# A change to a kernel

A Trainium2 kernel in raw Bass. Each change is traced through the code before it is run; then its result is given, and at the end why.

## The inputs

From the reference program:

~~~python
kernel_name = 'mk_recurrent_d1_jaxref_r8_78caa7'
~~~

The reference program's inputs, by name, type and shape:

~~~text
L0_attn_hidden_states: float32 [2, 1024, 512]
L0_attn_in_proj_w: float32 [10304, 512]
L0_attn_conv_weight: float32 [6144, 4]
L0_attn_conv_bias: float32 [6144]
L0_attn_dt_bias: float32 [64]
L0_attn_A_log: float32 [64]
L0_attn_D: float32 [64]
L0_attn_norm_weight: float32 [4096]
L0_attn_out_proj_w: float32 [512, 4096]
L0_ffn_lora_A: float32 [8, 16, 512]
L0_ffn_lora_B: float32 [8, 512, 16]
L0_ffn_W: float32 [512, 512]
L0_ffn_bias: float32 [512]
L0_ffn_lora_weights: float32 [8]
~~~

## The kernel

This version passes the check below. Parts that the changes do not touch are left out, as marked.

~~~python
from contextlib import ExitStack
import concourse.bass as bass
from concourse import mybir
F32 = mybir.dt.float32
F32R = mybir.dt.float32r
ALU = mybir.AluOpType
ACT = mybir.ActivationFunctionType
P = 128
BATCH, SEQ, DM = 2, 1024, 512
HEADS, HD, NS, GROUPS, TAPS = 64, 64, 128, 8, 4
INNER = HEADS * HD
GC = INNER // GROUPS
GH = HEADS // GROUPS
CONV = INNER + 2 * GROUPS * NS
KT = DM // P
XT = GC // P
MT = XT + 2
BLK = 512
NCH = SEQ // P
CPB = BLK // P
NBLK = SEQ // BLK
# ... lines 22 to 24 left out
A_LOG_MAX = 88.7
EXP_ZERO = -200.0
# ... lines 27 to 35 stand in the diff
        self.engine, self.passed = engine, {}
    def wait_ge(self, sem, n):
        if n > self.passed.get(sem.name, 0):
            self.passed[sem.name] = n
            self.engine.wait_ge(sem, n)
# ... lines 41 to 44 left out
def inner(i):
    return (NCH - 1) * (i // NCH) + min(i % NCH, NCH - 2) + 1
# ... lines 47 to 53 stand in the diff
    return (1, 0, 3, 2, 5, 4) if nb == NB // 2 else tuple(range(MT))
def conv_no(nb, m):
    return nb * MT + tile_order(nb).index(m)
def conv_early(i):
    nb, r = i // CPB + 1, i % CPB
    return nb * MT + 2 * r - 1 if r and nb < NB else None
# ... lines 60 to 64 left out
def tile_of(k):
    nb, at = divmod(k, MT)
    m = tile_order(nb)[at]
    g, blk = nb // NBLK % GROUPS, nb % NBLK
    return nb, m, blk, g * MT + m
def finished(i):
    u = i - DRAIN
    return u // (NCH * GROUPS) * NCH + u % NCH if u >= 0 and group(u) % GROUPS == GROUPS - 1 else None
# ... lines 73 to 76 left out
def build(nc, hidden, w_in_t, conv_w, conv_b, dt_bias, a_log, d_skip, norm_w, w_out_t,
          lora_a, lora_b_t, w_ffn_t, ffn_bias, lora_w, out):
    ctx = ExitStack()
    with ctx:
# ... lines 81 to 88 left out
        ffn_d = nc.dram_tensor("ffn_d", [BATCH, NCH, P, DM], F32).ap()
# ... lines 90 to 95 left out
        wgate_hi = sb("wgate_hi", [P, KT, GC], F32R)
        wgate_lo = sb("wgate_lo", [P, KT, GC], F32R)
        wout_hi = sb("wout_hi", [P, XT, DM], F32R)
        wout_lo = sb("wout_lo", [P, XT, DM], F32R)
# ... lines 100 to 106 left out
        skip = sb("skip", [P, GC])
        xw = sb("xw", [P, GC])
# ... lines 109 to 112 left out
        sgate = sb("sgate", [P, CPB, CPB, P])
        cpre = [sb(f"cpre{i}", [P, GH, P]) for i in range(2)]
        ynt_hi = sb("ynt_hi", [P, XT, P], F32R)
        ynt_lo = sb("ynt_lo", [P, XT, P], F32R)
        state = [sb(f"state{i}", [NS, GC]) for i in range(2)]
        prefix_dt = sb("prefix_dt", [P, NCH, P])
        total_bc = sb("total_bc", [P, NCH * HEADS])
        io = sb("io", [P, DM])
# ... lines 121 to 141 left out
        turned_x, ps_g = bank("turned_x"), bank("ps_g")
        ps_gate, ps_out, ps_y, ps_s = bank("ps_gate"), bank("ps_out"), bank("ps_y"), bank("ps_s")
# ... lines 144 to 150 stand in the diff
            landed_stage0 landed_stage1 scaled hi_dt lo_dt hi_cx lo_cx hi_cbc lo_cbc hi_gate lo_gate
            hi_out lo_out
            mm_conv tap0 tail edge_in edge_sum taps silu
            landed_decay0 landed_decay1 landed_decay2
            landed_rows0 landed_rows1 st_rows10 st_rows11 st_rows00 st_rows01
            mm_t dtx scan last xw mm_bt b_tok mm_g M skip cpre mm_gate sgate mm_in mm_u
# ... lines 157 to 163 left out
        ffn_st = [S["ffn_st0"], S["ffn_st1"]]
        st_xn = [S["st_xn0"], S["st_xn1"], S["st_xn2"], S["st_xn3"]]
        landed_xn = [S["landed_xn0"], S["landed_xn1"]]
# ... lines 167 to 175 left out
        lora_a_sb, lora_b_sb, lora_bs_sb, bias_sb = (scratch[:, i * DM:(i + 1) * DM] for i in range(4))
        room = xc[0][:, :, :].rearrange("p m c -> p (m c)")
        ffn_raw = room[:, 0:KT * DM].rearrange("p (t c) -> p t c", t=KT)
        dt_raw = room[:, KT * DM:KT * (DM + P)].rearrange("p (t c) -> p t c", t=KT)
        def in_cols(a, n):
            return w_in_t[:, a:a + n].rearrange("(t p) c -> p t c", p=P)
        def staged(at, cols):
# ... lines 183 to 188 stand in the diff
        def gate_of(m):
            return sgate[:, :, m % CPB, :] if m // CPB % 2 == 0 else sgate[:, m % CPB, :, :]
        def turns(ps):
            return ps[:, :].rearrange("p (t c) -> p t c", t=KT)
        def chunk_cols(c):
            return slice(c * P, (c + 1) * P)
        def block_cols(c):
            return chunk_cols(c % CPB)
        RATES = [(1, 0), (1, 1), (0, 0), (0, 1)]
        def rate_rooms(q):
            b, j = RATES[q]
            if j == 0:
                return [decay[1][:, 0:BLK], decay[1][:, BLK:], decay[2][:, 0:BLK], decay[2][:, BLK:]]
            if b == 0:
# ... lines 203 to 209 stand in the diff
            return n if n < 6 else None
        block = ctx.enter_context(nc.Block())
        @block.sync
        def _(e):
            w = Waits(e)
            def norm_fetch(t):
                b, c = token(t)
                if t >= NCH:
                    w.wait_ge(S["turn_x"], t - NCH + 1)
                e.dma_start(out_sum[:, c, :], hidden[b, c * P:(c + 1) * P, :]).then_inc(landed_x[c], 16)
# ... lines 220 to 243 left out
            def rate(q, part):
                if part == 4:
                    rate_store(q)
                if part == 5:
                    rate_totals(q)
            def fetch_conv_x(g):
                at = 0 if g == 0 else 1
# ... lines 251 to 269 left out
            def fetch_out(g):
                w.wait_ge(S["hi_gate"], XT * (g + 1))
                w.wait_ge(S["lo_gate"], XT * (g + 1))
                e.dma_start(staged(0, DM), w_out_t[g % GROUPS * GC:(g % GROUPS + 1) * GC, :].rearrange(
                    "(t p) c -> p t c", p=P)).then_inc(landed_stage[0], 16)
            def fetch_decays(i):
                b, c = batch(i), i % NCH
                w.wait_ge(S["mm_in"], i - 2)
                if i in (1, 2):
                    w.wait_ge(S["mm_pt"], 3)
                    w.wait_ge(S["dstart"], 3)
                    w.wait_ge(st_rows[0, 0], 16)
                w.wait_ge(st_decays[b, c // CPB], 16)
                g = group(i) % GROUPS
                e.dma_start(decay[i % 3][:, :], decays_d[b, c, g * GH:(g + 1) * GH, :].rearrange(
                    "h i -> (h i)").partition_broadcast(P)).then_inc(landed_decay[i % 3], 16)
# ... lines 286 to 304 left out
            def reload_prefix(i):
# ... lines 306 to 312 left out
                e.dma_start(total_bc[:, c * HEADS:(c + 1) * HEADS],
                            totals_d[1, c].partition_broadcast(P)).then_inc(landed_prefix[c], 16)
            def fetch_last(f):
# ... lines 316 to 322 left out
                w.wait_ge(ffn_st[0], 16 * NCH)
                w.wait_ge(ffn_st[1], 16 * NCH)
                e.dma_start(io[:, :], ffn_d[b, c]).then_inc(S["landed_io"], 16)
                e.dma_start(x_again[:, :], hidden[b, c * P:(c + 1) * P, :]).then_inc(S["landed_io"], 16)
            def store(f):
                b, c = f // NCH, f % NCH
                w.wait_ge(S["fin2"], f + 1)
# ... lines 330 to 373 stand in the diff
                    for c in ((0, 1), (2,), (3,), ())[r]:
                        fetch_normed(blk * CPB + c)
                if i + 1 < N and (i + 1) % NCH:
                    fetch_rows(i + 1)
                if i > 0 and finished(i - 1) is not None:
                    store(finished(i - 1))
# ... lines 380 to 391 left out
            w.wait_ge(S["stored"], 16 * TOK)
# ... lines 393 to 396 left out
            for j in range(NBLK):
                w.wait_ge(st_prefix[j], 16)
                w.wait_ge(ffn_st[j], 16 * NCH)
        @block.scalar
        def _(e):
            w = Waits(e)
            def split_hi(hi, raw, tiles, done):
                for t in tiles:
# ... lines 405 to 412 stand in the diff
                                 ACT.Copy).then_inc(S["hi_gate"], 1)
            def split_conv_x(g, tiles):
                if g == 0:
                    w.wait_ge(landed_stage[0], 16)
                else:
                    w.wait_ge(landed_stage[1], 48 * g)
                    w.wait_ge(S["mm_conv"], (2 * g - 1) * MT + XT)
                split_hi(wconv_hi[:, :, 0:GC], staged(0 if g == 0 else 1, GC), tiles, S["hi_cx"])
            def split_conv_bc(g, tiles):
                w.wait_ge(landed_stage[1], 32 + 48 * g)
                if g > 0:
                    w.wait_ge(S["mm_conv"], 2 * g * MT)
                split_hi(wconv_hi[:, :, GC:], staged(1, 2 * NS), tiles, S["hi_cbc"])
            def conv(k):
                nb, m, blk, tile = tile_of(k)
                ps, acc = ps_conv[k % 2], xc[nb % 2][:, m, :]
                tap = convw_sb[:, tile, TAPS - 1:TAPS]
                w.wait_ge(S["mm_conv"], k + 1)
                if blk == 0:
                    w.wait_ge(S["edge_sum"], (TAPS - 1) * (nb // NBLK))
                    e.activation(tails[:, m, :], ps[:, BLK - TAPS + 1:], ACT.Copy).then_inc(S["tail"], 1)
                w.wait_ge(S["par"], 128)
                if nb == 0:
                    w.wait_ge(S["ffn_wh"], KT)
                    w.wait_ge(S["ffn_lo"], KT)
                elif nb == 1:
                    w.wait_ge(S["biased"], TOK)
                else:
                    w.wait_ge(S["mm_in"], CPB * (nb - 1))
                    w.wait_ge(S["skip"], CPB * (nb - 1))
                first = 0
                if blk:
                    first = TAPS - 1
                    w.wait_ge(S["edge_sum"], (TAPS - 1) * (nb // NBLK + 1))
                    for c in range(first):
                        e.activation(acc[:, c:c + 1], ps[:, c:c + 1], ACT.Identity, bias=edge[:, m, c:c + 1], scale=tap)
                e.activation(acc[:, first:], ps[:, first:], ACT.Identity, bias=convb_sb[:, tile, 0:1],
                             scale=tap).then_inc(S["tap0"], 1)
            def silu(k):
                nb, m, blk, tile = tile_of(k)
                w.wait_ge(S["taps"], taps_done(k))
                e.activation(xc[nb % 2][:, m, :], xc[nb % 2][:, m, :], ACT.Silu).then_inc(S["silu"], 1)
            def rate(q, part):
                b, j = RATES[q]
                zs, es, us, ds = rate_rooms(q)
                if part == 0:
                    w.wait_ge(S["mm_dt"], q + 1)
                    w.wait_ge(S["par"], 128)
                    if q == 2:
# ... lines 462 to 464 left out
                        w.wait_ge(st_totals[1, 0], 16)
                        w.wait_ge(st_prefix[0], 16)
# ... lines 467 to 472 stand in the diff
                    w.wait_ge(S["absz"], q + 1)
                    e.activation(es, es, ACT.Exp).then_inc(S["e"], 1)
# ... lines 475 to 483 left out
                elif part == 5:
# ... lines 485 to 488 left out
                    e.activation(prefix_dt[:, j * CPB:(j + 1) * CPB, :],
                                 ps_s[:, :].rearrange("p (c i) -> p c i", i=P), ACT.Copy).then_inc(S["pt"], 1)
            def norm_hi(t):
# ... lines 492 to 494 left out
                if t >= NCH:
                    w.wait_ge(S["mm_dt"], 1 + c // CPB)
                    w.wait_ge(st_xn[c % CPB], 32 if c < CPB else 64)
                e.activation(xn_hi[:, :, chunk_cols(c)], turns(ps), ACT.Copy).then_inc(S["hi"], 1)
            e.dma_start(loraw_sb[:, :], lora_w).then_inc(S["lora_par"], 16)
            for dst, src in [(dtb_sb[0:HEADS, :], dt_bias), (dtb_sb[HEADS:P, :], dt_bias),
                             (nega_sb[0:HEADS, :], a_log), (nega_sb[HEADS:P, :], a_log),
# ... lines 502 to 537 stand in the diff
                left = BATCH * GROUPS - 1 - g
                if 0 <= m < N and conv_late(m) is not None:
                    conv(conv_late(m))
                if 0 <= m < N and conv_late(m) is not None:
# ... lines 542 to 548 stand in the diff
                    w.wait_ge(S["mm_bt"], inner(i))
                    w.wait_ge(S["mm_u"], inner(i) - 1)
                    e.activation(b_tok[:, :], ps_g[:, 0:P], ACT.Copy).then_inc(S["b_tok"], 1)
                if u >= 0:
# ... lines 553 to 557 left out
                    e.activation(mean_square[:, u % 2:u % 2 + 1], ps_g[:, 2 * P:2 * P + 1], ACT.Identity, bias=eps[:, :],
                                 scale=1.0 / GC).then_inc(S["var2"], 1)
                if 0 <= m < N:
# ... lines 561 to 566 left out
                    e.activation(square[:, :], ps_y[:, :], ACT.Square).then_inc(S["square"], 1)
                if i < N and conv_early(i) is not None:
                    conv(conv_early(i))
# ... lines 570 to 585 stand in the diff
                    if at == 5 and left:
                        split_gate(g + 1, (2, 3))
                    if at == 0:
                        w.wait_ge(landed_stage[0], 48 + 32 * g)
                        w.wait_ge(S["par"], 128)
                        for t in range(XT):
                            tile = g % GROUPS * XT + t
                            e.activation(staged(0, DM)[:, t, :], staged(0, DM)[:, t, :], ACT.Copy,
                                         scale=normw_sb[:, tile:tile + 1]).then_inc(S["scaled"], 1)
                    if at == 2 and left:
                        split_conv_x(g + 1, range(KT))
                    if at == 4 and left:
# ... lines 598 to 607 stand in the diff
            def stats_of(t):
                b, c = token(t)
# ... lines 610 to 615 left out
                e.tensor_scalar(rstd[:, c:c + 1], mean_var[:, c, 1:2], EPS, None, ALU.add).then_inc(S["var"], 1)
# ... lines 617 to 622 left out
            def norm_lo(t):
                b, c = token(t)
                cols = chunk_cols(c)
                ps = turned[t % 2]
                w.wait_ge(S["hi"], t + 1)
                if t >= NCH:
                    w.wait_ge(S["mm_dt"], 1 + c // CPB)
                    w.wait_ge(st_xn[c % CPB], 32 if c < CPB else 64)
                e.tensor_tensor(xn_lo[:, :, cols], turns(ps), xn_hi[:, :, cols].bitcast(F32),
                                ALU.subtract).then_inc(S["lo"], 1)
            def taps(k):
                nb, m, blk, tile = tile_of(k)
                ps, acc = ps_conv[k % 2], xc[nb % 2][:, m, :]
                w.wait_ge(S["tap0"], k + 1)
                for d in range(1, TAPS):
                    w.wait_ge(S["taps"], taps_done(k - 1) + d - 1 if d > 1 else 0)
                    e.scalar_tensor_tensor(acc[:, d:], ps[:, 0:BLK - d], convw_sb[:, tile, TAPS - 1 - d:TAPS - d],
                                           acc[:, d:], ALU.mult, ALU.add).then_inc(S["taps"], 1)
            def rate(q, part):
# ... lines 642 to 654 left out
                elif part == 3:
# ... lines 656 to 659 left out
                    e.tensor_tensor(ds, ds, es, ALU.subtract).then_inc(S["dt"], 1)
                    w.wait_ge(S["dt"], 2 * q + 1)
                    e.scalar_tensor_tensor(ds, zs, 0.0, ds, ALU.max, ALU.add).then_inc(S["dt"], 1)
# ... lines 663 to 665 left out
                elif part == 4:
# ... lines 667 to 675 left out
                    e.tensor_tensor_scan(ds[heads, :], es[heads, :], zs[heads, :], 0.0, ALU.mult,
                                         ALU.add).then_inc(S["pfx"], 1)
            for s in range(STEPS):
                if s < TOK:
# ... lines 680 to 715 stand in the diff
                if 0 <= m < N and conv_late(m) is not None:
                    taps(conv_late(m))
                if i < N:
# ... lines 719 to 722 left out
                    if b == 0:
                        w.wait_ge(S["pt"], 3 + c // CPB)
# ... lines 725 to 732 left out
                    e.tensor_tensor_scan(d[:, :], d[:, :], eye8[:, :, :].rearrange("p h i -> p (h i)"), 0.0,
                                         ALU.mult, ALU.add).then_inc(S["scan"], 1)
                    if c < NCH - 1:
                        w.wait_ge(S["scan"], i + 1)
                        w.wait_ge(S["xw"], inner(i) - 1)
# ... lines 738 to 743 stand in the diff
                if 0 <= m < N:
                    w.wait_ge(S["mm_in"], m + 1)
                    w.wait_ge(S["skip"], m + 1)
                    e.tensor_tensor(ps_y[:, :], ps_y[:, :], skip[:, :], ALU.add).then_inc(S["y"], 1)
                if 0 <= m < N and cm < NCH - 1:
                    new = state[(group(m) + cm) % 2]
                    w.wait_ge(S["mm_u"], inner(m))
                    w.wait_ge(S["sdec"], decayed(m - 1) if m > 0 else 0)
                    if cm > 0:
                        e.tensor_tensor(new[:, :], ps_s[:, :], new[:, :], ALU.add).then_inc(S["state"], 1)
# ... lines 754 to 763 stand in the diff
                    e.tensor_tensor(turns(ps_y), turns(ps_y), gate_of(m), ALU.mult).then_inc(S["yg"], 1)
                if u >= 0:
# ... lines 766 to 768 left out
                    if group(u) % GROUPS == 0:
                        if batch(u) > 0:
                            w.wait_ge(S["stored"], 16 * (u % NCH + 1))
                        e.tensor_scalar(acc, ps_out[:, :], scale, None, ALU.mult).then_inc(S["osum"], 1)
                    else:
                        w.wait_ge(S["osum"], u - NCH + 1)
                        e.scalar_tensor_tensor(acc, ps_out[:, :], scale, acc, ALU.mult, ALU.add).then_inc(S["osum"], 1)
                if 0 <= m < N:
                    w.wait_ge(S["hi2"], m + 1)
                    w.wait_ge(S["mm_out"], m)
                    e.tensor_tensor(ynt_lo[:, :, :], turns(ps_y), ynt_hi[:, :, :].bitcast(F32),
                                    ALU.subtract).then_inc(S["lo2"], 1)
                if i < N and conv_early(i) is not None:
                    taps(conv_early(i))
                if i < N:
                    w.wait_ge(S["scan"], i + 1)
                    w.wait_ge(S["mm_g"], i + 1)
                    w.wait_ge(S["last"], inner(i))
# ... lines 787 to 794 stand in the diff
            def split_lo(lo, raw, hi, tiles, done):
                for t in tiles:
                    e.tensor_tensor(lo[:, t, :], raw[:, t, :], hi[:, t, :].bitcast(F32), ALU.subtract).then_inc(done, 1)
            def split_gate(g, tiles):
                for t in tiles:
                    cols = chunk_cols(t)
                    w.wait_ge(S["hi_gate"], XT * g + t + 1)
                    e.tensor_tensor(wgate_lo[:, :, cols], staged(0, GC)[:, :, cols], wgate_hi[:, :, cols].bitcast(F32),
                                    ALU.subtract).then_inc(S["lo_gate"], 1)
            def split_conv_x(g, tiles):
                for t in tiles:
                    w.wait_ge(S["hi_cx"], KT * g + t + 1)
                    split_lo(wconv_lo[:, :, 0:GC], staged(0 if g == 0 else 1, GC), wconv_hi[:, :, 0:GC], [t], S["lo_cx"])
            def split_conv_bc(g, tiles):
                for t in tiles:
                    w.wait_ge(S["hi_cbc"], KT * g + t + 1)
                    split_lo(wconv_lo[:, :, GC:], staged(1, 2 * NS), wconv_hi[:, :, GC:], [t], S["lo_cbc"])
            def split_out(g, tiles):
                for t in tiles:
                    w.wait_ge(S["hi_out"], XT * g + t + 1)
                    split_lo(wout_lo, staged(0, DM), wout_hi, [t], S["lo_out"])
            def edges(g):
                tiles = slice(g % GROUPS * MT, (g % GROUPS + 1) * MT)
                w.wait_ge(S["tail"], MT * (g + 1))
                w.wait_ge(S["tap0"], MT * (2 * g + 1))
                w.wait_ge(S["par"], 128)
                for d in range(TAPS - 1, 0, -1):
# ... lines 822 to 827 left out
                    e.tensor_tensor(edge[:, :, 0:d], edge_in[:, :, 0:d], before,
                                    ALU.add).then_inc(S["edge_sum"], 1)
# ... lines 830 to 834 left out
            def fin_multiply(f):
# ... lines 836 to 842 stand in the diff
                acc = out_sum[:, c, :]
                w.wait_ge(S["fin1"], f + 1)
                e.tensor_tensor(acc, acc, x_again[:, :], ALU.add).then_inc(S["fin2"], 1)
# ... lines 846 to 851 left out
            e.memset(eps[:, :], EPS).then_inc(S["half"], 1)
# ... lines 853 to 872 stand in the diff
                if u >= 0:
                    col = slice(u % 2, u % 2 + 1)
# ... lines 875 to 877 left out
                if i < N:
                    g, at = divmod(i, NCH)
# ... lines 880 to 897 left out
                if 0 <= m < N:
                    bm, cm, gm = batch(m), m % NCH, group(m) % GROUPS
                    w.wait_ge(S["square"], m + 1)
                    e.tensor_tensor(square[:, 0:2 * P], square[:, 0:2 * P], square[:, 2 * P:], ALU.add).then_inc(S["sum1"], 1)
                    w.wait_ge(S["sum1"], m + 1)
                    w.wait_ge(S["mm_ssq"], m)
                    e.tensor_tensor(square_sum[:, :], square[:, 0:P], square[:, P:2 * P], ALU.add).then_inc(S["sum2"], 1)
                    if cm < NCH - 2:
                        new, dec = state[(group(m) + cm) % 2], state[(group(m) + cm + 1) % 2]
                        w.wait_ge(S["state"], inner(m))
                        if bm == 0:
                            w.wait_ge(S["pt"], 3 + (cm + 1) // CPB)
# ... lines 910 to 917 left out
                if i < N:
                    nb, gi = i // CPB, group(i) % GROUPS
# ... lines 920 to 926 stand in the diff
                if i < N and i % NCH == 0:
                    edges(group(i))
                if f is not None:
# ... lines 930 to 932 left out
        def _(e):
            w = Waits(e)
            def passes(ps, a, b, n, second, third, done):
                (a_hi, a_lo), (b_hi_, b_lo_) = a, b
                for t in range(n):
                    e.matmul(ps, a_hi(t), b_hi_(t), start=t == 0, stop=False)
                second()
                for t in range(n):
                    e.matmul(ps, a_lo(t), b_hi_(t), start=False, stop=False)
                third()
                for t in range(n - 1):
                    e.matmul(ps, a_hi(t), b_lo_(t), start=False, stop=False)
                e.matmul(ps, a_hi(n - 1), b_lo_(n - 1), start=False, stop=True).then_inc(done, 1)
            def xn_cols(cols):
                return lambda t: xn_hi[:, t, cols], lambda t: xn_lo[:, t, cols]
            def weights(hi, lo, cols):
                return lambda t: hi[:, t, cols], lambda t: lo[:, t, cols]
            def turn_x(t):
                b, c = token(t)
                src, ps = out_sum[:, c, :], turned[t % 2]
# ... lines 953 to 958 left out
            def conv(k):
                nb, m, blk, tile = tile_of(k)
                g = nb // NBLK
                ready = NCH + (blk + 1) * CPB
                if m < XT:
                    w.wait_ge(S["hi_cx"], KT * (g + 1))
                else:
                    w.wait_ge(S["hi_cbc"], KT * (g + 1))
                w.wait_ge(S["hi"], ready)
                if nb >= NB // 2:
                    w.wait_ge(landed_xn[blk], 32 * CPB)
                def w_lo_ready():
                    w.wait_ge(S["lo_cx"] if m < XT else S["lo_cbc"], KT * (g + 1))
                def xn_lo_ready():
                    w.wait_ge(S["lo"], ready)
                w.wait_ge(S["taps"], taps_done(k - 2))
                passes(ps_conv[k % 2][:, :], weights(wconv_hi, wconv_lo, chunk_cols(m)),
                       xn_cols(slice(blk * BLK, (blk + 1) * BLK)), KT, w_lo_ready, xn_lo_ready, S["mm_conv"])
            def rate(q, part):
                b, j = RATES[q]
                if part == 0:
                    ready = (0 if b == 1 else NCH) + (j + 1) * CPB
# ... lines 981 to 1023 stand in the diff
                w.wait_ge(S["dtx"], i)
                w.wait_ge(S["xw"], inner(i - 1) if i > 0 else 0)
                for t in range(XT):
# ... lines 1027 to 1044 stand in the diff
                xb, cc = xc[i // CPB % 2], block_cols(i % NCH)
                cm, gm = m % NCH, group(m)
                if u >= 0:
                    gu = group(u)
                    w.wait_ge(S["z"], len(RATES))
                    w.wait_ge(S["osum"], u)
                    w.wait_ge(S["hi2"], u + 1)
                    w.wait_ge(S["hi_out"], XT * (gu + 1))
                    passes(ps_out[:, :], (lambda t: ynt_hi[:, t, :], lambda t: ynt_lo[:, t, :]),
                           weights(wout_hi, wout_lo, slice(0, DM)), XT,
                           lambda: w.wait_ge(S["lo2"], u + 1), lambda: w.wait_ge(S["lo_out"], XT * (gu + 1)),
                           S["mm_out"])
# ... lines 1057 to 1063 stand in the diff
                        w.wait_ge(S["state"], inner(m - 1))
                        w.wait_ge(S["cpre"], later(m))
                        before, c_left = state[(gm + cm - 1) % 2], cpre[(later(m) - 1) % 2]
                    for two in range(0, GH, 2):
                        for h in (two, two + 1):
                            y_h = ps_y[h % 2 * HD:(h % 2 + 1) * HD, h // 2 * P:(h // 2 + 1) * P]
# ... lines 1070 to 1083 left out
                if i < N and i % NCH < NCH - 1:
                    w.wait_ge(S["silu"], conv_no(i // CPB, XT) + 1)
                    w.wait_ge(S["M"], i)
                    w.wait_ge(S["var2"], u if u >= 0 else 0)
                    w.wait_ge(S["lo"], TOK)
                    e.transpose(ps_g[:, 0:P], xb[:, XT, cc], eye).then_inc(S["mm_bt"], 1)
                if i < N and conv_early(i) is not None:
# ... lines 1091 to 1100 stand in the diff
                    e.matmul(ps_s[:, :], b_tok[:, :], xw[:, :], start=True, stop=True).then_inc(S["mm_u"], 1)
                if i < N and conv_late(i) is not None:
                    conv(conv_late(i))
                if i + 1 < N:
                    turn_xc(i + 1)
                if i < N:
                    w.wait_ge(S["silu"], conv_no(i // CPB, XT + 1) + 1)
# ... lines 1108 to 1145 left out
~~~

## The check

Each version is built for the chip and then run in the instruction-level simulator with its race detector on. The run must end, and the outputs must be finite and agree with the reference within bounds. A version can fail by a data race, a semaphore race, a deadlock, NaN or inf, wrong values, a read of memory that it has not written, or a refusal by the build. The simulator fills memory that was never written with NaN and refuses most reads of bytes that still belong to an earlier tile.

## Change 1, to the kernel above

~~~diff
--- before.py
+++ after.py
@@ -27,9 +27,9 @@
 NB = GROUPS * NBLK * BATCH
 N = NB * CPB
 TOK = BATCH * NCH
-LAG = 4
 DRAIN = 2
-STEPS = TOK + LAG
+CONV_AT, GATE_AT = 14, 20
+STEPS = GATE_AT + CPB + 1
 TURN = N // 2 - NCH + 1
 class Waits:
     def __init__(self, engine):
@@ -47,7 +47,10 @@
 def later(i):
     return (NCH - 1) * (i // NCH) + i % NCH
 def gated(i):
-    return range(0, CPB) if i == 0 else range(i + CPB - 1, min(i + CPB, N))
+    return range(i + CPB - 1, min(i + CPB, N)) if i > 0 else ()
+def linear_at(s):
+    t = s - 3 if s < CONV_AT - 1 else s - 4
+    return t if 0 <= t < TOK and s != CONV_AT - 1 else None
 def decayed(i):
     return (NCH - 2) * (i // NCH) + min(i % NCH, NCH - 3) + 1
 def tile_order(nb):
@@ -144,7 +147,7 @@
         turned = [turned_x, ps_g]
         S = {name: sem(name) for name in """
             lora_par par eye loraw lora_b stat mv var half rstd norm turn_x hi lo
-            wffn landed_ffn landed_dt mm_ffn ffn_wl ffn_wh ffn_lo biased ffn_act ffn_st0 ffn_st1
+            wffn landed_ffn landed_dt mm_ffn ffn_wl ffn_wh ffn_lo biased ffn_copy ffn_act landed_bias ffn_st0 ffn_st1
             nega mm_dt z absz e u negc lnu ru cru dt da dexp zero ecopy estart dstart pfx mm_pt pt
             st_decays10 st_decays11 st_decays00 st_decays01 st_totals10 st_totals11 st_totals00 st_totals01
             st_prefix0 st_prefix1 landed_totals0 landed_totals1
@@ -183,6 +186,8 @@
             return stage[at][:, 0:KT * cols].rearrange("p (t c) -> p t c", t=KT)
         def token(t):
             return 1 - t // NCH, t % NCH
+        ffn_room = [skip, xw]
+        dt_hi, dt_lo = ynt_hi, ynt_lo
         ffn_out = [sgate[:, i, :, :].rearrange("p t i -> p (t i)") for i in range(2)]
         def gate_slot(k):
             return sgate[:, k % CPB, :, :] if k // CPB % 2 == 0 else sgate[:, :, k % CPB, :]
@@ -203,7 +208,7 @@
                 return [out_sum[:, c, :] for c in range(CPB, NCH)]
             return [io[:, :], x_again[:, :], prefix_dt[:, CPB:, :].rearrange("p c i -> p (c i)"), square[:, :]]
         def rate_part(s):
-            return [(q, s - at) for q, at in ((0, 6), (1, 10), (2, 14), (3, 18)) if 0 <= s - at < 7 and s < STEPS]
+            return [(q, s - at) for q, at in ((0, 6), (1, 10), (2, 13), (3, 17)) if 0 <= s - at < 7]
         def part_of(q, n):
             if RATES[q][0] == 1:
                 return n if n < 3 else n - 1 if n > 3 else None
@@ -330,44 +335,45 @@
                 e.dma_start(out[b, c * P:(c + 1) * P, :], out_sum[:, c, :]).then_inc(S["stored"], 16)
             norm_fetch(0)
             norm_fetch(1)
-            for dst, src in ((lora_a_sb, lora_a), (lora_b_sb, lora_b_t), (bias_sb, ffn_bias.partition_broadcast(P))):
+            for dst, src in ((lora_a_sb, lora_a), (lora_b_sb, lora_b_t)):
                 e.dma_start(dst, src).then_inc(S["wffn"], 16)
+            norm_fetch(2)
+            norm_fetch(3)
             e.dma_start(ffn_raw, w_ffn_t.rearrange("(t p) c -> p t c", p=P)).then_inc(S["landed_ffn"], 16)
             for i in range(2):
                 e.dma_start(dt_raw[:, :, i * HEADS:(i + 1) * HEADS],
                             in_cols(INNER + CONV, HEADS)).then_inc(S["landed_dt"], 16)
-            for t in range(2, NCH):
+            e.dma_start(bias_sb, ffn_bias.partition_broadcast(P)).then_inc(S["landed_bias"], 16)
+            for t in range(4, NCH):
                 norm_fetch(t)
             fetch_conv_x(0)
             fetch_conv_bc(0)
             for s in range(STEPS):
                 if 1 <= s <= NCH:
                     norm_fetch(s - 1 + NCH)
-                if s >= LAG:
-                    t = s - LAG
+                t = linear_at(s - 2)
+                if t is not None:
                     b, c = token(t)
-                    w.wait_ge(S["ffn_act"], t + 1)
-                    e.dma_start(ffn_d[b, c], ffn_out[t % 2]).then_inc(ffn_st[c % 2], 16)
+                    w.wait_ge(S["biased"], t + 1)
+                    e.dma_start(ffn_d[b, c], ffn_out[t % 2]).then_inc(ffn_st[t % 2], 16)
                 if 4 <= s < NCH + 4:
                     keep_normed(s - 4)
                 for q, n in rate_part(s):
-                    rate(q, part_of(q, n) if q < 3 else 0)
-                if s == 3 + KT:
+                    rate(q, part_of(q, n))
+                if s == 9:
                     fetch_gate(0)
-                if s == 8 + KT:
+                if s == 13:
                     fetch_conv_x(1)
-            fetch_decays(0)
-            fetch_out(0)
+                if s == 18:
+                    fetch_out(0)
+                if s == 19:
+                    fetch_decays(0)
             for i in range(N + DRAIN):
                 f = finished(i)
                 g, at = divmod(i, NCH)
                 left = BATCH * GROUPS - 1 - g
                 if i + 1 < N:
                     fetch_decays(i + 1)
-                if i == 2:
-                    rate(3, 4)
-                if i == 3:
-                    rate(3, 5)
                 if 0 <= i - TURN < NCH:
                     reload_prefix(i)
                     blk, r = divmod(i - TURN, CPB)
@@ -405,8 +411,6 @@
                     e.activation(hi[:, t, :], raw[:, t, :], ACT.Copy).then_inc(done, 1)
             def split_gate(g, tiles):
                 w.wait_ge(landed_stage[0], 32 + 32 * g)
-                if g == 0:
-                    w.wait_ge(S["mm_ffn"], KT + TOK)
                 for t in tiles:
                     w.wait_ge(S["mm_gate"], NCH * g - CPB + t + 1 if g > 0 else 0)
                     e.activation(wgate_hi[:, :, chunk_cols(t)], staged(0, GC)[:, :, chunk_cols(t)],
@@ -467,6 +471,7 @@
                         w.wait_ge(st_rows[1, 0], 16)
                     if q == 3:
                         w.wait_ge(S["turn_x"], TOK)
+                    w.wait_ge(S["z"], q)
                     e.activation(zs, ps_out[:, :], ACT.Identity,
                                  bias=dtb_sb[:, 0:1]).then_inc(S["z"], 1)
                 elif part == 1:
@@ -502,36 +507,45 @@
                              (convw_sb[:, :, :], conv_w), (convb_sb[:, :, :], conv_b), (normw_sb[:, :], norm_w),
                              (dskip_sb[:, :], d_skip)]:
                 e.dma_start(dst, src).then_inc(S["par"], 16)
+            def gate_silu(k):
+                w.wait_ge(S["mm_gate"], k + 1)
+                w.wait_ge(S["yg"], k - CPB + 1 if k >= CPB else 0)
+                if k < CPB:
+                    w.wait_ge(ffn_st[0], 16 * NCH)
+                    w.wait_ge(ffn_st[1], 16 * NCH)
+                e.activation(gate_slot(k), turns(ps_gate), ACT.Silu).then_inc(S["sgate"], 1)
             for s in range(STEPS):
                 if 1 <= s <= TOK:
                     norm_hi(s - 1)
-                if s == 1:
+                if s == 3:
+                    w.wait_ge(S["landed_dt"], 32)
+                    for t in range(KT):
+                        e.activation(dt_hi[:, t, :], dt_raw[:, t, :], ACT.Copy).then_inc(S["hi_dt"], 1)
                     for t in range(KT):
                         w.wait_ge(S["ffn_wl"], t + 1)
-                        e.activation(wgate_hi[:, t, :], ffn_raw[:, t, :], ACT.Copy).then_inc(S["ffn_wh"], 1)
-                if s == 3:
-                    w.wait_ge(S["landed_dt"], 32)
-                    split_hi(wout_hi[:, :, 0:P], dt_raw, range(KT), S["hi_dt"])
+                        e.activation(wout_hi[:, t, :], ffn_raw[:, t, :], ACT.Copy).then_inc(S["ffn_wh"], 1)
                     w.wait_ge(S["nega"], 1)
                     e.activation(nega_sb[:, :], nega_sb[:, :], ACT.Exp).then_inc(S["nega"], 1)
-                if s >= LAG:
-                    t = s - LAG
-                    w.wait_ge(S["biased"], t + 1)
-                    w.wait_ge(ffn_st[t % 2], 16 * (t // 2))
-                    e.activation(ffn_out[t % 2], skip[:, :], ACT.Silu).then_inc(S["ffn_act"], 1)
+                t = linear_at(s - 1)
+                if t is not None:
+                    w.wait_ge(S["mm_ffn"], KT + t + 1)
+                    w.wait_ge(S["biased"], t - 1)
+                    e.activation(ffn_room[t % 2][:, :], (ps_y if t % 2 == 0 else ps_gate)[:, :],
+                                 ACT.Copy).then_inc(S["ffn_copy"], 1)
+                if s > GATE_AT:
+                    gate_silu(s - GATE_AT - 1)
+                    for k in {1: (0, 1), 2: (2, 3), 3: (4, 5)}.get(s - GATE_AT, ()):
+                        silu(k)
                 for q, n in rate_part(s):
-                    if q < 3 or n == 0:
-                        rate(q, part_of(q, n))
-                if 3 <= s < 3 + KT:
-                    split_conv_x(0, [s - 3])
-                if 8 <= s < 8 + KT:
-                    split_conv_bc(0, [s - 8])
-                if s >= 14:
-                    conv(s - 14)
-                    if s > 14:
-                        silu(s - 15)
-            silu(MT - 1)
-            split_gate(0, range(XT))
+                    rate(q, part_of(q, n))
+                if 5 <= s < 5 + KT:
+                    split_conv_x(0, [s - 5])
+                if 9 <= s < 9 + KT:
+                    split_conv_bc(0, [s - 9])
+                if 13 <= s < 13 + XT:
+                    split_gate(0, [s - 13])
+                if CONV_AT < s <= CONV_AT + MT:
+                    conv(s - 1 - CONV_AT)
             for i in range(N + DRAIN):
                 m, u = i - 1, i - DRAIN
                 g, at = divmod(i, NCH)
@@ -542,7 +556,7 @@
                     silu(conv_late(m))
                 if i < N and at == 1:
                     w.wait_ge(S["scaled"], XT * (g + 1))
-                    w.wait_ge(S["mm_dt"], len(RATES))
+                    w.wait_ge(S["mm_ffn"], KT + TOK)
                     w.wait_ge(S["mm_out"], NCH * g)
                     split_hi(wout_hi, staged(0, DM), range(XT), S["hi_out"])
                 if i < N and at < NCH - 1:
@@ -570,16 +584,10 @@
                 if 0 <= m < N:
                     w.wait_ge(S["yg"], m + 1)
                     w.wait_ge(S["mm_out"], m)
+                    w.wait_ge(S["mm_dt"], len(RATES))
                     e.activation(ynt_hi[:, :, :], turns(ps_y), ACT.Copy).then_inc(S["hi2"], 1)
-                if i == 3:
-                    rate(3, 5)
                 for k in gated(i):
-                    w.wait_ge(S["mm_gate"], k + 1)
-                    w.wait_ge(S["yg"], k - CPB + 1 if k >= CPB else 0)
-                    if k < CPB:
-                        w.wait_ge(ffn_st[0], 16 * NCH)
-                        w.wait_ge(ffn_st[1], 16 * NCH)
-                    e.activation(gate_slot(k), turns(ps_gate), ACT.Silu).then_inc(S["sgate"], 1)
+                    gate_silu(k)
                 if i < N:
                     if at == 3 and left:
                         split_gate(g + 1, (0, 1))
@@ -598,10 +606,10 @@
                         split_conv_bc(g + 1, range(KT))
                     if conv_early(i) is not None:
                         silu(conv_early(i))
-                if i in (0, 1):
-                    if i == 0:
-                        rate(3, 1)
-                    rate(3, (2, 3)[i])
+                f = finished(i)
+                if f is not None:
+                    w.wait_ge(S["landed_io"], 32 * (f + 1))
+                    e.activation(io[:, :], io[:, :], ACT.Silu).then_inc(S["ffn_act"], 1)
         @block.vector
         def _(e):
             w = Waits(e)
@@ -680,36 +688,30 @@
                     stats_of(s)
                 if 1 <= s <= TOK:
                     norm_apply(s - 1)
+                if 2 <= s <= TOK + 1:
+                    norm_lo(s - 2)
                 if s == 1:
                     w.wait_ge(S["lora_par"], 16)
                     e.tensor_scalar(loraw_sb[:, :], loraw_sb[:, :], LORA_SCALE, None, ALU.mult).then_inc(S["loraw"], 1)
-                    w.wait_ge(S["wffn"], 48)
+                    w.wait_ge(S["wffn"], 32)
                     w.wait_ge(S["loraw"], 1)
                     e.tensor_scalar(lora_bs_sb, lora_b_sb, loraw_sb[:, 0:1], None, ALU.mult).then_inc(S["lora_b"], 1)
+                if s == 3:
                     w.wait_ge(S["landed_ffn"], 16)
                     for t in range(KT):
                         w.wait_ge(S["mm_ffn"], t + 1)
                         e.tensor_tensor(ffn_raw[:, t, :], ffn_raw[:, t, :], ps_conv[t % 2][:, :],
                                         ALU.add).then_inc(S["ffn_wl"], 1)
-                if s == 3:
+                if s == 2:
                     w.wait_ge(S["par"], 128)
                     e.tensor_scalar(nega_sb[:, :], nega_sb[:, :], A_LOG_MAX, None, ALU.min).then_inc(S["nega"], 1)
+                if s == 4:
                     w.wait_ge(S["nega"], 2)
                     e.tensor_scalar(nega_sb[:, :], nega_sb[:, :], -1.0, None, ALU.mult).then_inc(S["nega"], 1)
-                if 2 <= s <= TOK + 1:
-                    norm_lo(s - 2)
-                if s >= LAG:
-                    t = s - LAG
-                    w.wait_ge(S["mm_ffn"], KT + t + 1)
-                    w.wait_ge(S["ffn_act"], t)
-                    e.tensor_tensor(skip[:, :], (ps_y if t % 2 == 0 else ps_gate)[:, :], bias_sb,
-                                    ALU.add).then_inc(S["biased"], 1)
                 for q, n in rate_part(s):
-                    if q < 3:
-                        rate(q, part_of(q, n))
-                if s > 14:
-                    taps(s - 15)
-            taps(MT - 1)
+                    rate(q, part_of(q, n))
+                if CONV_AT < s <= CONV_AT + MT:
+                    taps(s - 1 - CONV_AT)
             for i in range(N + DRAIN):
                 m, u = i - 1, i - DRAIN
                 cm = m % NCH
@@ -738,6 +740,7 @@
                         e.tensor_tensor(last[:, :, :], by_head(d[:, :])[:, :, P - 1:P], step_size.unsqueeze(2),
                                         ALU.mult).then_inc(S["last"], 1)
                         w.wait_ge(S["last"], inner(i))
+                        w.wait_ge(S["biased"], TOK)
                         w.wait_ge(S["mm_u"], inner(i) - 1)
                         e.tensor_tensor(by_head(xw[:, :]), by_head(turned_x[:, :]),
                                         last[:, :, :].to_broadcast([P, GH, HD]), ALU.mult).then_inc(S["xw"], 1)
@@ -754,10 +757,6 @@
                     else:
                         w.wait_ge(S["mm_in"], m - 1)
                         e.tensor_copy(new[:, :], ps_s[:, :]).then_inc(S["state"], 1)
-                if i == 0:
-                    rate(3, 1)
-                if i == 2:
-                    rate(3, 4)
                 if 0 <= m < N:
                     w.wait_ge(S["square"], m + 1)
                     w.wait_ge(S["sgate"], m // CPB * CPB + CPB)
@@ -787,8 +786,6 @@
                     e.tensor_tensor(by_head(d[:, :]), by_head(d[:, :]),
                                     ps_g[:, P:2 * P].unsqueeze(1).to_broadcast([P, GH, P]),
                                     ALU.mult).then_inc(S["M"], 1)
-                if i in (0, 1):
-                    rate(3, (2, 3)[i])
         @block.gpsimd
         def _(e):
             w = Waits(e)
@@ -836,7 +833,7 @@
                 b, c = f // NCH, f % NCH
                 acc = out_sum[:, c, :]
                 w.wait_ge(S["osum"], (b * GROUPS + GROUPS - 1) * NCH + c + 1)
-                w.wait_ge(S["landed_io"], 32 * (f + 1))
+                w.wait_ge(S["ffn_act"], f + 1)
                 e.tensor_tensor(acc, acc, io[:, :], ALU.mult).then_inc(S["fin1"], 1)
             def fin_add(f):
                 b, c = f // NCH, f % NCH
@@ -853,20 +850,27 @@
             for s in range(STEPS):
                 if s < TOK:
                     norm_rstd(s)
-                if s == 1:
+                if s == 3:
+                    for t in range(KT):
+                        w.wait_ge(S["hi_dt"], t + 1)
+                        e.tensor_tensor(dt_lo[:, t, :], dt_raw[:, t, :], dt_hi[:, t, :].bitcast(F32),
+                                        ALU.subtract).then_inc(S["lo_dt"], 1)
                     for t in range(KT):
                         w.wait_ge(S["ffn_wl"], t + 1)
                         w.wait_ge(S["ffn_wh"], t + 1)
-                        split_lo(wgate_lo, ffn_raw, wgate_hi, [t], S["ffn_lo"])
-                if s == 3:
-                    for t in range(KT):
-                        w.wait_ge(S["hi_dt"], t + 1)
-                        split_lo(wout_lo[:, :, 0:P], dt_raw, wout_hi[:, :, 0:P], [t], S["lo_dt"])
-                if 3 <= s < 3 + KT:
-                    split_conv_x(0, [s - 3])
-                if 8 <= s < 8 + KT:
-                    split_conv_bc(0, [s - 8])
-            split_gate(0, range(XT))
+                        split_lo(wout_lo, ffn_raw, wout_hi, [t], S["ffn_lo"])
+                t = linear_at(s - 1)
+                if t is not None:
+                    w.wait_ge(S["ffn_copy"], t + 1)
+                    w.wait_ge(S["landed_bias"], 16)
+                    w.wait_ge(ffn_st[t % 2], 16 * (t // 2))
+                    e.tensor_tensor(ffn_out[t % 2], ffn_room[t % 2][:, :], bias_sb, ALU.add).then_inc(S["biased"], 1)
+                if 5 <= s < 5 + KT:
+                    split_conv_x(0, [s - 5])
+                if 9 <= s < 9 + KT:
+                    split_conv_bc(0, [s - 9])
+                if 13 <= s < 13 + XT:
+                    split_gate(0, [s - 13])
             for i in range(N + DRAIN):
                 m, u = i - 1, i - DRAIN
                 f = finished(i)
@@ -920,7 +924,7 @@
                     w.wait_ge(S["silu"], max(conv_no(nb, t) for t in range(XT)) + 1)
                     w.wait_ge(S["par"], 128)
                     w.wait_ge(S["y"], i)
-                    w.wait_ge(S["ffn_act"], TOK)
+                    w.wait_ge(S["biased"], TOK)
                     e.tensor_tensor(turns(skip), xc[nb % 2][:, 0:XT, block_cols(i % NCH)],
                                     dskip_sb[:, gi * XT:(gi + 1) * XT].unsqueeze(2).to_broadcast([P, XT, P]),
                                     ALU.mult).then_inc(S["skip"], 1)
@@ -981,43 +985,58 @@
                     w.wait_ge(S["hi_dt"], KT)
                     w.wait_ge(S["hi"], ready)
                     w.wait_ge(S["z"], q)
-                    passes(ps_out[:, :], weights(wout_hi, wout_lo, slice(0, P)),
+                    passes(ps_out[:, :], (lambda t: dt_hi[:, t, :], lambda t: dt_lo[:, t, :]),
                            xn_cols(slice(j * BLK, (j + 1) * BLK)), KT,
                            lambda: w.wait_ge(S["lo_dt"], KT), lambda: w.wait_ge(S["lo"], ready), S["mm_dt"])
                 elif part == 5:
                     ds = rate_rooms(q)[3]
                     w.wait_ge(S["pfx"], q + 1)
                     w.wait_ge(S["pt"], q)
-                    if q == 3:
-                        w.wait_ge(S["state"], 3)
                     for i in range(CPB - 1):
                         e.transpose(ps_s[:, i * P:(i + 1) * P], ds[:, i * P:(i + 1) * P], eye)
                     e.transpose(ps_s[:, (CPB - 1) * P:], ds[:, (CPB - 1) * P:], eye).then_inc(S["mm_pt"], 1)
+            def gate(k):
+                t, blk, group_no = k % XT, k // XT % NBLK, k // NCH
+                w.wait_ge(S["ffn_copy"], TOK)
+                w.wait_ge(S["sgate"], k)
+                w.wait_ge(S["hi_gate"], XT * group_no + t + 1)
+                w.wait_ge(S["hi"], TOK if k >= XT else NCH + CPB)
+                w.wait_ge(S["lo"], TOK if k >= XT else NCH + CPB)
+                if k >= N // 2:
+                    w.wait_ge(landed_xn[blk], 32 * CPB)
+                passes(ps_gate[:, :], weights(wgate_hi, wgate_lo, chunk_cols(t)),
+                       xn_cols(slice(blk * BLK, (blk + 1) * BLK)), KT,
+                       lambda: w.wait_ge(S["lo_gate"], XT * group_no + t + 1), lambda: None, S["mm_gate"])
             for s in range(STEPS):
                 if 1 <= s <= TOK:
                     turn_x(s - 1)
-                if s == 1:
+                if s == 2:
                     w.wait_ge(S["lora_b"], 1)
-                    w.wait_ge(S["wffn"], 48)
+                    w.wait_ge(S["wffn"], 32)
                     for t in range(KT):
                         w.wait_ge(S["ffn_wl"], t - 1)
                         e.matmul(ps_conv[t % 2][:, :], lora_a_sb[:, t * P:(t + 1) * P], lora_bs_sb, start=True,
                                  stop=True).then_inc(S["mm_ffn"], 1)
-                if 3 <= s < 3 + TOK:
-                    t = s - 3
+                for q, n in rate_part(s):
+                    if part_of(q, n) == 0:
+                        rate(q, 0)
+                if CONV_AT <= s < CONV_AT + MT:
+                    w.wait_ge(S["ffn_wl"], KT)
+                    conv(s - CONV_AT)
+                t = linear_at(s)
+                if t is not None:
                     b, c = token(t)
                     w.wait_ge(S["hi"], t + 1)
                     w.wait_ge(S["ffn_wh"], KT)
-                    w.wait_ge(S["biased"], t - 1)
+                    w.wait_ge(S["ffn_copy"], t - 1)
                     passes((ps_y if t % 2 == 0 else ps_gate)[:, :], xn_cols(chunk_cols(c)),
-                           weights(wgate_hi, wgate_lo, slice(0, GC)), KT,
+                           weights(wout_hi, wout_lo, slice(0, DM)), KT,
                            lambda: w.wait_ge(S["lo"], t + 1), lambda: w.wait_ge(S["ffn_lo"], KT), S["mm_ffn"])
+                if GATE_AT <= s < GATE_AT + CPB:
+                    gate(s - GATE_AT)
                 for q, n in rate_part(s):
-                    if q < 3 or n == 0:
-                        rate(q, part_of(q, n))
-                if s >= 14:
-                    w.wait_ge(S["ffn_wl"], KT)
-                    conv(s - 14)
+                    if part_of(q, n) == 5:
+                        rate(q, 5)
             def turn_xc(i):
                 nb = i // CPB
                 w.wait_ge(S["lo"], TOK - 1)
@@ -1027,18 +1046,6 @@
                     w.wait_ge(S["silu"], conv_no(nb, t) + 1)
                     tr = e.transpose(turned_x[:, t * P:(t + 1) * P], xc[nb % 2][:, t, block_cols(i % NCH)], eye)
                 tr.then_inc(S["mm_t"], 1)
-            def gate(k):
-                t, blk, group_no = k % XT, k // XT % NBLK, k // NCH
-                w.wait_ge(S["biased"], TOK)
-                w.wait_ge(S["sgate"], k)
-                w.wait_ge(S["hi_gate"], XT * group_no + t + 1)
-                w.wait_ge(S["hi"], TOK)
-                w.wait_ge(S["lo"], TOK)
-                if k >= N // 2:
-                    w.wait_ge(landed_xn[blk], 32 * CPB)
-                passes(ps_gate[:, :], weights(wgate_hi, wgate_lo, chunk_cols(t)),
-                       xn_cols(slice(blk * BLK, (blk + 1) * BLK)), KT,
-                       lambda: w.wait_ge(S["lo_gate"], XT * group_no + t + 1), lambda: None, S["mm_gate"])
             turn_xc(0)
             for i in range(N + DRAIN):
                 m, u = i - 1, i - DRAIN
@@ -1057,7 +1064,7 @@
                 if 0 <= m < N:
                     mx, dx = decay[m % 3], dtx[m % 2]
                     w.wait_ge(S["M"], m + 1)
-                    w.wait_ge(S["biased"], TOK)
+                    w.wait_ge(S["ffn_copy"], TOK)
                     w.wait_ge(S["dtx"], m + 1)
                     w.wait_ge(S["lo2"], m)
                     if cm > 0:
@@ -1091,10 +1098,8 @@
                     conv(conv_early(i))
                 for k in gated(i):
                     gate(k)
-                if i == 3:
-                    rate(3, 5)
                 if i < N and i % NCH < NCH - 1:
-                    w.wait_ge(S["pt"], 3 if i < 3 else 4)
+                    w.wait_ge(S["pt"], len(RATES))
                     w.wait_ge(S["b_tok"], inner(i))
                     w.wait_ge(S["xw"], inner(i))
                     w.wait_ge(S["state"], inner(m) if m >= 0 else 0)
~~~

### Trace

1. Hunks in order.
 - Constants: LAG goes; CONV_AT=14, GATE_AT=20, STEPS=25. `gated(0)` is empty. `linear_at` is new.
 - Semaphores `ffn_copy` and `landed_bias` are added.
 - `ffn_room=[skip, xw]`; `dt_hi, dt_lo = ynt_hi, ynt_lo`. Rate starts become 6, 10, 13, 17, all in the prologue.
 - Sync: the bias DMA gets its own semaphore, stores wait `biased`, and fetch_gate/conv_x/out/decays move to s=9, 13, 18, 19.
 - Scalar: dt and ffn high parts at s=3 (ffn into wout_hi), PSUM copy to ffn_room, gate_silu and silu at s=21..24, and a final Silu on `io`.
 - Vector: norm_lo is earlier in the step, the lora add is at s=3, the bias add is gone, and xw waits `biased`.
 - GpSimd: low parts, bias add, and fin_multiply waits `ffn_act`.
 - PE: lora at s=2, conv at 14..19, gate at 20..23, rate part 0 before the linear and part 5 last.

2. `linear_at`: s=3..12 gives t=0..9, s=13 gives None, s=14..19 gives t=10..15. That is 16 tokens, each once. Scalar uses s-1 (last at 20), GpSimd s-1 (20), Sync s-2 (21). All lie below 25, so `mm_ffn` reaches 4+16=20 and `ffn_copy` and `biased` reach 16.

3. Does the startup lock? PE at s=2 does turn_x(1), then lora t=0,1, then waits `ffn_wl` 1 for t=2. Vector raises it at s=3, after norm_apply(2) and norm_lo(1). norm_lo(1) needs `hi` 2 from Scalar s=2, which needs turn_x(1), already issued before lora. The first two lora adds need `mm_ffn` 1 and 2, both available. Scalar s=3 needs turn_x(2), at PE s=3, after the lora block; nothing in Vector's s=3 needs Scalar's s=3. `nega` goes 1 (Vector s=2), 2 (Scalar s=3), 3 (Vector s=4). The chain runs.

4. FFN weights in wout_hi/wout_lo: ffn_raw[:, t, :] is [128, 512] and wout_hi[:, t, :] is [128, 512]. PE waits `ffn_wh` 4 and `ffn_lo` 4. The real output weights overwrite at i=1 behind `w.wait_ge(S["mm_ffn"], KT + TOK)`; GpSimd's wout_lo write follows `hi_out`. The removed `mm_dt` wait belonged to dt weights that no longer live there.

5. dt weights in ynt_hi/ynt_lo: [P, 4, 128], and the lambdas give [128, 128] stationary tiles, F32R as before. The first overwrite is hi2 at m=0, behind the added `w.wait_ge(S["mm_dt"], len(RATES))`; ynt_lo waits `hi2`. Raw dt data sits in columns 2048..2559 of xc[0], which is tile m=4. conv(4) writes it after Scalar passed `mm_dt` 1, which PE raises only after `lo_dt` 4. No reader is left.

6. ffn_room ping-pong: copy t waits `biased` t-1, so t=2 needs biased(0) done. PE's linear t waits `ffn_copy` t-1, freeing ps_y or ps_gate of t-2. ffn_out t waits `ffn_st[t%2]` ≥ 16*(t//2): t=2 needs 16, t=15 needs 112. Later writers of skip wait `biased` 16, and xw has gained the same wait. The bias add runs on GpSimd with SBUF operands only (skip/xw, scratch, sgate), which respects the Trainium skill's PSUM page: GpSimd never touches PSUM.

7. Is xn overwritten while the linear reads it? norm_hi(8) is at Scalar s=9; Scalar at s=8 has already waited `mm_ffn` for t=4. Likewise norm_hi(t+8) follows the copy of t+4. Vector's norm_lo waits `hi`, so it inherits that. norm_hi(12) also needs `mm_dt` 2 (PE s=10) and `st_xn[0]` 64 (Sync s=8). These close.

8. Rates. Room use: q0 takes s=6..12 and q2 s=13..18 on decay[1], decay[2]. q2's part 0 waits st_totals, st_prefix and st_rows of q0, issued by Sync no later than s=12. Does Sync s=12 depend on Scalar s=13? Its part 5 of q0 needs `pt` 1 from Scalar s=12, fed by PE's last action at s=12, which needs `pfx` 1 from Vector s=11. No cycle. q1 and q2 overlap at s=14..16 in different rooms; q1 comes first in each step. q3's p0 at s=17 needs `lo` 16 (Vector s=17, before its rate work) and `turn_x` 16 (PE s=16). q3's part 5 at s=22 needs `pfx` 4 from s=21. The bodies of parts 1 to 4 are partly left out; the old main loop also called no scalar part 4 for q3, so calling it now matches what q0..q2 already do.

9. Conv: PE conv(k) is at s=14+k, Scalar conv and Vector taps at s=15+k. conv(2) at PE s=16 needs taps(0) of Vector s=15, which needs tap0 at Scalar s=15. Scalar's s=16 waits rate 5 of q1 at the end of PE s=16, which needs only Vector s=15. No loop forms. ps_conv after lora is guarded by `ffn_wl` 4. silu 0..5 runs at s=21,22,23, after tap0 and taps end at s=20.

10. Gates: PE gate(0) at s=20 waits `ffn_copy` 16. Scalar reaches that at s=20 from `mm_ffn` at PE s=19. gate_silu(0) at s=21 waits both ffn_st at 128. Sync's last store is first in its s=21, needing `biased` 16 at GpSimd s=20. Is Sync held earlier? fetch_out(0) at s=18 needs hi_gate/lo_gate 4, done at s=16; fetch_decays(0) at s=19 needs st_decays[0,0], stored at s=17. It advances. gate(1) needs `sgate` 1 from s=21. `hi` ≥ 12 suffices, because k<4 reads block 0 only. The main loop then starts at k=4 when i=1, with no gap or repeat.

11. Stage 0: conv_x lands 16, gate 32 (s=9, after splits at 5..8), out 48 (s=18, after gate splits at 13..16). Scalar waits 16, 32, 48. fetch_conv_x(1) at s=13 follows the bc splits 9..12. These fit.

12. Does fetch_decays(0) at s=19 touch scratch still holding the bias? The line placing scratch is left out. The `nb == 1` wait on `biased` TOK in conv points to xc[1], not decay[0]. Nothing printed contradicts this.

13. Tail: ffn_d now holds pre-activation sums; Scalar applies Silu to io after `landed_io` 32*(f+1), and GpSimd waits `ffn_act` f+1, which also covers x_again. Silu is last in Scalar's step, so Sync's fetch cannot need anything behind it. The value is the same silu(x + bias), applied once.

14. PSUM ps_s: q3's transposes now precede all state use, and mm_u waits `pt` 4. The dropped `state` 3 wait is then unneeded. ps_y in the main loop waits `ffn_copy` 16.

15. No fault emerges. The riskiest new access is dt weights in ynt_hi, closed by the `mm_dt` wait before hi2; next is xw as FFN room, closed by the `biased` TOK wait. The residual doubt is in unprinted rate and scratch lines. The forecast is a pass.

Verdict before the run: it passes the check (chance of passing: 83 in 100).

### Result

The version passed the check.

## Why change 1 passed

A near version deadlocked:

~~~text
DeadlockException: Deadlock detected!
simulate(): machine quiescent with 5 timeline(s) still parked — deadlock:
  Core 0: ACT waits for PE, PE waits for ACT.
  Core 0: ACT is stuck at I-1109 (EventSemaphore, just before kernel.py:494): s_mm_pt (Sem145) is 3 and must be >= 4. PE I-12414 (Matmult, kernel.py:997) would add 1, but comes 17 instructions after I-12395, where PE is stuck.
  Core 0: PE is stuck at I-12395 (EventSemaphore, just before kernel.py:942): s_sgate (Sem200) is 1 and must be >= 2. ACT I-1112 (Activation, kernel.py:516) would add 1, but comes 2 instructions after I-1109, where ACT is stuck; 126 more instructions would add to it.
[cut]
~~~

From that version to this one:

~~~diff
--- before.py
+++ after.py
@@ -533,4 +533,8 @@
                     e.activation(ffn_room[t % 2][:, :], (ps_y if t % 2 == 0 else ps_gate)[:, :],
                                  ACT.Copy).then_inc(S["ffn_copy"], 1)
+                if s > GATE_AT:
+                    gate_silu(s - GATE_AT - 1)
+                    for k in {1: (0, 1), 2: (2, 3), 3: (4, 5)}.get(s - GATE_AT, ()):
+                        silu(k)
                 for q, n in rate_part(s):
                     rate(q, part_of(q, n))
@@ -543,8 +547,4 @@
                 if CONV_AT < s <= CONV_AT + MT:
                     conv(s - 1 - CONV_AT)
-                if s > GATE_AT:
-                    gate_silu(s - GATE_AT - 1)
-                    for k in {1: (0, 1), 2: (2, 3), 3: (4, 5)}.get(s - GATE_AT, ()):
-                        silu(k)
             for i in range(N + DRAIN):
                 m, u = i - 1, i - DRAIN
~~~

The riskiest point is step s=22 of the prologue. PE runs `gate(2)`, which waits `sgate` ≥ 2, and only after it `rate(3, 5)`, whose last transpose raises `mm_pt` to 4. ACT in the same step has two jobs that PE's order ties together: `gate_silu(1)`, which raises `sgate` to 2, and part 5 of rate 3, whose copy to `prefix_dt` needs `mm_pt` 4. PE's order forces ACT's order: the gate Silu must come first.

This version places `if s > GATE_AT: gate_silu(s - GATE_AT - 1)` before `for q, n in rate_part(s)`. So `sgate` reaches 2, `gate(2)` runs, the transposes run, and ACT's part 5 is released.

The near version had that block after the rate loop. Its message shows the cycle: ACT stuck with `s_mm_pt` 3 where 4 is needed, PE stuck with `s_sgate` 1 where 2 is needed. ACT I-1112, which would add to `sgate`, comes 2 instructions after the stuck I-1109; PE I-12414 comes 17 after the stuck I-12395. The two differing places are just this move.

The rule comes from the code and the message: each engine's stream meets its waits in program order, so an increment placed behind a blocked wait cannot release it.

On a chip. No chip run of this version is shown, and a pass in the simulator leaves that open.

The trace in hindsight. The forecast was right, but the deciding order was not traced. Step 8 put rate 3's part 5 at s=22 and step 10 stopped at `sgate` 1; neither joined it to `gate(2)` and `gate_silu(1)`.

Step 7, "norm_hi(t+8) follows the copy of t+4", is false for t=6 and 7: `linear_at(13)` is None, so the latest earlier copies are 9 and 10, that is t+3. The overwrite stays safe, since copy t is enough.

Step 9, "needs only Vector s=15", is false: PE at s=16 also waits `ffn_copy` 11, from Scalar s=15, and `pt` 1. No cycle follows.

Step 12 guessed at the unprinted placement of `scratch`. The pass shows no fault there in the simulator.

To carry over. When work is moved into a shared prologue step, list for each engine pair the order of waits and increments inside that one step, at the step where two schedules first overlap: if PE needs `sgate` before it can raise `mm_pt`, ACT must raise `sgate` before it waits for `mm_pt`.
